# A change to a kernel

A Trainium2 kernel in raw Bass. Each change is traced through the code before it is run; then its result is given, and at the end why.

## The inputs

From the reference program:

~~~python
kernel_name = 'mk_adaln_attn_ffn_d1_seqx_r4_317c47'
~~~

The reference program's inputs, by name, type and shape:

~~~text
x: float32 [16, 256, 256]
cond_1024: float32 [16, 256]
L0_cond_w_q: float32 [256, 256]
L0_cond_b_q: float32 [256]
L0_cond_w_k: float32 [256, 256]
L0_cond_b_k: float32 [256]
L0_cond_w_v: float32 [256, 256]
L0_cond_b_v: float32 [256]
L0_cond_w_o: float32 [256, 256]
L0_cond_b_o: float32 [256]
L0_cond_w_f1: float32 [256, 1024]
L0_cond_b_f1: float32 [1024]
L0_cond_w_f2: float32 [1024, 256]
L0_cond_b_f2: float32 [256]
L0_cond_w_ada: float32 [256, 1536]
L0_cond_b_ada: float32 [1536]
L0_attn_wq: float32 [256, 256]
L0_attn_wk: float32 [256, 256]
L0_attn_wv: float32 [256, 256]
L0_attn_wgq: float32 [256, 128]
L0_attn_wgk: float32 [256, 128]
L0_attn_wgv: float32 [256, 128]
L0_attn_r_out_w: float32 [128, 256]
L0_attn_gate_local_w: float32 [16, 16]
L0_attn_gate_remote_w: float32 [16, 16]
L0_attn_w_out: float32 [256, 256]
L0_cond2_weight: float32 [256, 256]
L0_ffn_Wg: float32 [4, 256]
L0_ffn_bg: float32 [4]
L0_ffn_Wi: float32 [1024, 256]
L0_ffn_Wo: float32 [256, 1024]
L0_ffn_A: float32 [4, 4, 256]
L0_ffn_B: float32 [4, 1024, 4]
~~~

## The kernel

This version passes the check below. Parts that the changes do not touch are left out, as marked.

~~~python
import math
from contextlib import ExitStack
import numpy as np
import concourse.bass as bass
from concourse import mybir
F32 = mybir.dt.float32
F32R = mybir.dt.float32r
BF16 = mybir.dt.bfloat16
I32 = mybir.dt.int32
ALU = mybir.AluOpType
ACT = mybir.ActivationFunctionType
AX = mybir.AxisListType
NB, S, D, FF = 16, 256, 256, 1024
NT = 2 * NB
EPS = 1e-7
TMAX = float(np.float32(1.0 - 1e-5))
CL = math.atanh(TMAX)
def _beta(a, b):
    return math.exp(math.lgamma(a) + math.lgamma(b) - math.lgamma(a + b))
RT = _beta(8, 0.5) / _beta(128, 0.5)
class Lane:
    def __init__(self, nc, ctx, name, limit=16000):
        self.nc, self.ctx, self.name, self.limit = nc, ctx, name, limit
        self.ops, self.count, self.turn = [], limit, 0
    def put(self, fn, *after, mark=True):
        token = None
        if mark:
            if self.count >= self.limit:
                self.sem = self.ctx.enter_context(self.nc.semaphore(f"s_{self.name}{self.turn}"))
                self.turn += 1
                self.count = 0
            self.count += 1
            token = (self.sem, self.count)
        self.ops.append((fn, flat(after), token))
        return token
    def dma(self, fn, sem, value, *after):
        self.ops.append((fn, flat(after), (sem, 16)))
        return (sem, value)
    def play(self, eng):
        seen = {}
        for fn, after, token in self.ops:
            for sem, value in after:
                if seen.get(sem.name, 0) < value:
                    seen[sem.name] = value
                    eng.wait_ge(sem, value)
            ins = fn(eng)
            if token is not None:
                ins.then_inc(token[0], 16 if token[1] == 16 and "d_" in token[0].name else 1)
def flat(x):
    if x is None:
        return []
    if isinstance(x, tuple) and len(x) == 2 and isinstance(x[1], int) and not isinstance(x[0], (tuple, list)):
        return [x]
    return [t for y in x for t in flat(y)]
class Ring:
    def __init__(self, tiles):
        self.tiles, self.free = tiles, [(None, i) for i in range(len(tiles))]
    def take(self):
        assert self.free, "no tile is free"
        over, i = self.free.pop(0)
        return self.tiles[i], over, i
    def give(self, i, *over):
        self.free.append((flat(over), i))
def grab(ring):
    while not ring.free:
        yield
    return ring.take()
def weave(*gens):
    live = [[g, n, 0] for g, n in gens if g is not None]
    counts = []
    while live:
        live.sort(key=lambda s: (s[2] + 1) / s[1])
        s = live[0]
        try:
            next(s[0])
            s[2] += 1
        except StopIteration:
            counts.append((s[0].__name__, s[2]))
            live.remove(s)
    return counts
def program(nc, A, out, nb=NB, taps=None):
    ctx = ExitStack()
    with ctx:
        def sb(name, shape, dt=F32):
            return ctx.enter_context(nc.sbuf_tensor(name, shape, dt))
        pe, act, dve, pool, sp = (Lane(nc, ctx, n) for n in ("pe", "act", "dve", "pool", "sp"))
        loads = {}
        def load(name, dst, src, lane=sp, *after):
            sem = ctx.enter_context(nc.semaphore(f"d_{name}"))
            loads[name] = lane.dma(lambda e: e.dma_start(dst, src), sem, 16, *after)
            return loads[name]
        S2 = Ring([ctx.enter_context(nc.psum_tensor(f"pS{i}", [128, 1024], F32)) for i in range(2)])
        PO = Ring([ctx.enter_context(nc.psum_tensor("pO", [128, 512], F32))])
        G = Ring([ctx.enter_context(nc.psum_tensor(f"pG{i}", [128, 512], F32)) for i in range(3)])
        X = sb("X", [128, NT, D])
        X1 = X
        XR = [sb(f"XR{i}", [128, 2, D]) for i in range(2)]
# ... lines 98 to 101 left out
        zselr = sb("zselr", [128, 24])
# ... lines 103 to 110 left out
        GG = sb("GG", [128, 2, 258])
# ... lines 112 to 114 left out
        wout = sb("wout", [128, 2, D])
# ... lines 116 to 129 left out
        FR = sb("FR", [128, 8192])
        FA = sb("FA", [128, 12800])
        frp, fap = [0], [0]
        FW = sb("FW", [128, 3072])
        SQ = sb("SQ", [128, 2, 768])
        fwp = [0]
        def cut(arena, ptr, *shape):
            n = int(np.prod(shape))
            a = arena[:, ptr[0]:ptr[0] + n]
            ptr[0] += n
            assert ptr[0] <= arena.shape[1], (ptr, arena.shape)
            names = "abcdef"[:len(shape)]
            if len(shape) == 1:
                return a
            kw = {names[i]: shape[i] for i in range(1, len(shape))}
            return a.rearrange(f"p ({' '.join(names)}) -> p {' '.join(names)}", **kw)
        def bc(ap, n):
            shape = list(ap.shape)
            return ap.unsqueeze(len(shape)).broadcast_to(shape + [n])
        def chain(lane, fns, *after):
            tok = after
            for fn in fns:
                tok = lane.put(fn, tok)
                yield tok
        def need(kind, b):
            while b >= 0 and (kind, b) not in T:
                yield
        def ts(o, i, s1, s2, op0, op1=None):
            if op1 is None:
                return lambda e: e.tensor_scalar(o, i, s1, None, op0)
            return lambda e: e.tensor_scalar(o, i, s1, s2, op0, op1)
        def tt(o, a, b, op):
            return lambda e: e.tensor_tensor(o, a, b, op)
        def stt(o, a, s, b, op0, op1):
            return lambda e: e.scalar_tensor_tensor(out=o, in0=a, scalar=s, in1=b, op0=op0, op1=op1)
        def red(o, i, op=ALU.add, negate=False):
            return lambda e: e.tensor_reduce(o, i, AX.X, op, negate=negate)
        def rsqrt(x, y, a, b):
            fns = [ts(a.bitcast(I32), x.bitcast(I32), 1, None, ALU.logical_shift_right),
                   ts(y.bitcast(I32), a.bitcast(I32), -1.0, float(0x5F3759DF), ALU.mult, ALU.add)]
            for _ in range(3):
                fns += [tt(a, y, y, ALU.mult), stt(b, a, -0.5, x, ALU.mult, ALU.mult),
                        stt(y, b, 1.5, y, ALU.add, ALU.mult)]
            return fns
        def mm(o, lhsT, rhs, start, stop, *after, mark=False):
            return pe.put(lambda e: e.matmul(o, lhsT, rhs, start=start, stop=stop, skip_group_check=True),
                          *after, mark=mark)
        def tr(o, i, *after, mark=False):
            return pe.put(lambda e: e.transpose(o, i, ident[:, :]), *after, mark=mark)
        def acopy(o, i, *after):
            return act.put(lambda e: e.activation(o, i, ACT.Copy), *after)
        turn = [0]
        def evac(o, i, *after):
            turn[0] += 1
            if turn[0] % 3 == 0:
                return dve.put(lambda e: e.tensor_copy(o, i), *after)
            return acopy(o, i, *after)
        wqkv, bqkv, wo, bo = (cut(FW, fwp, *n) for n in ((2, 768), (768,), (2, D), (D,)))
        xv = A["x"].rearrange("b (t p) d -> p (b t) d", p=128)
# ... lines 189 to 231 left out
        load("WoT", WoT[:, :, :], A["WoT"].rearrange("(c p) n -> p c n", p=128))
        def ln_prep(mean, var, ss, r, n, *after):
            a, b, y, t, z, p, q, m = (lp[:, i, 0:n] for i in range(8))
            yield from chain(dve, [
                tt(a, mean, mean, ALU.mult), tt(a, a, var, ALU.add),
                ts(ss, a, 256.0, 0.0, ALU.mult, ALU.add), ts(z, ss, EPS * EPS, None, ALU.max)], *after)
            yield from chain(dve, rsqrt(z, y, a, b), dve_last())
            yield from chain(dve, [tt(t, z, y, ALU.mult), ts(t, t, TMAX, None, ALU.min),
                                   ts(q, t, -1.0, 1.0, ALU.mult, ALU.add)], dve_last())
            yield from chain(dve, [lambda e: e.reciprocal(b, q), stt(q, t, 1.0, b, ALU.add, ALU.mult)], dve_last())
            tok = act.put(lambda e: e.activation(p, q, ACT.Ln), dve_last())
            yield from chain(dve, [
                tt(z, t, t, ALU.mult), ts(a, z, 1.0 / 11, None, ALU.mult),
                stt(a, a, 1.0 / 9, z, ALU.add, ALU.mult), stt(a, a, 1.0 / 7, z, ALU.add, ALU.mult),
                stt(a, a, 1.0 / 5, z, ALU.add, ALU.mult), stt(a, a, 1.0 / 3, z, ALU.add, ALU.mult),
                stt(a, a, 1.0, t, ALU.add, ALU.mult), ts(m, t, 0.25, None, ALU.is_lt),
                stt(a, p, -0.5, a, ALU.mult, ALU.add), tt(a, a, m, ALU.mult),
                stt(a, p, 0.5, a, ALU.mult, ALU.add), tt(q, a, y, ALU.mult),
                tt(a, q, q, ALU.mult), tt(a, a, var, ALU.mult), ts(z, a, 1e-6, None, ALU.add)], dve_last(), tok)
            yield from chain(dve, rsqrt(z, y, a, b), dve_last())
            yield from chain(dve, [tt(r, q, y, ALU.mult)], dve_last())
        def dve_last():
            return (dve.sem, dve.count)
        def act_last():
            return (act.sem, act.count)
        def pool_last():
            return (pool.sem, pool.count)
        T = {}
# ... lines 260 to 266 left out
        NN = 2 * nb
# ... lines 268 to 270 left out
        def P_(t):
            return loads[t]
# ... lines 273 to 276 left out
        t1 = pool.put(lambda e: e.memset(w1T[:, :, 257:258], 0.0))
        tb = pool.put(lambda e: e.tensor_copy(w1T[:, :, 256:257], b1c.unsqueeze(2)), P_("b1c"))
        consts = pool_last()
        bank, over, gi = G.take()
# ... lines 281 to 291 left out
        bank, over, gi = G.take()
# ... lines 293 to 308 left out
        bank, over, gi = G.take()
# ... lines 310 to 323 left out
        t1 = dve.put(ts(ysT[:, :, :], condT[:, :, :], 1.0 / 16, None, ALU.mult), P_("cond"))
# ... lines 325 to 327 left out
        bank, over, gi = G.take()
# ... lines 329 to 339 left out
        t1 = dve.put(lambda e: e.tensor_copy(Bh[:, :].bitcast(F32R), Bf[:, :]), [P_(f"B{r}") for r in range(8)])
# ... lines 341 to 349 left out
        QsT = [cut(FR, frp, 8, 256) for _ in range(2)]
        KsT = [cut(FR, frp, 8, 256) for _ in range(2)]
        PT = Ring([cut(FA, fap, 1024) for _ in range(4)])
        mT = cut(FA, fap, 2, 256)
        tT = cut(FA, fap, 2, 256)
        HL = cut(FA, fap, 2, 16, 4, 16)
        Vg = [cut(FA, fap, 2, 16, 32) for _ in range(2)]
        U = cut(FA, fap, 2, 768)
        OT = cut(FA, fap, 4, 256)
        O = cut(FA, fap, 2, 256)
        xn = cut(FA, fap, 2, 256)
        JK = sb("JK", [128, 2, 256])
        Z = sb("Z", [128, 2, 256])
        UO = sb("UO", [128, 2, 256])
# ... lines 364 to 370 left out
        ph1 = [setup_done, T["vg", 1], [P_(k) for k in ("wqkv", "bqkv", "wo", "bo")]]
        def s_mod(b, src, mean, r, sh, base, *after):
            for t in range(2):
                i = 2 * b + t
# ... lines 375 to 401 left out
        def s_qkv(b):
# ... lines 403 to 409 left out
            for t in range(2):
# ... lines 411 to 432 left out
                yield
            T["mTread", 1, b] = t1
            hf = [red(h_s[:, :, 48:51], h_s[:, :, 0:48].rearrange("p t (g h) -> p t g h", g=3)),
                  ts(h_s[:, :, 0:51], h_s[:, :, 0:51], EPS * EPS, None, ALU.max)]
            hf += rsqrt(h_s[:, :, 0:51], h_y[:, :, 0:51], h_a[:, :, 0:51], h_b[:, :, 0:51])
            hf += [ts(h_a[:, :, 48:51], h_y[:, :, 48:51], CL, 1.0, ALU.mult, ALU.min),
                   ts(h_a[:, :, 48:51], h_a[:, :, 48:51], RT, None, ALU.mult)]
            yield from chain(dve, hf, [T["hss", b, t] for t in range(2)], T.get(("hread", b - 1)))
            for t in range(2):
                tk = dve.put(stt(h_b[:, t, 0:48].rearrange("p (g h) -> p g h", g=3),
                                 h_y[:, t, 0:48].rearrange("p (g h) -> p g h", g=3), CL,
                                 bc(h_a[:, t, 48:51], 16), ALU.mult, ALU.min), dve_last())
            T["hf", b] = tk
            yield
            vg = Vg[b % 2]
            for t in range(2):
                uv = U[:, t, :].rearrange("p (h d) -> p h d", d=16)
                tv = dve.put(tt(vg[:, t, :, 0:16], uv[:, 32:48], bc(h_b[:, t, 32:48], 16), ALU.mult), tk,
                             T.get(("pv", b - 2)))
                yield
                tq = dve.put(tt(uv[:, 0:32], uv[:, 0:32], bc(h_b[:, t, 0:32], 16), ALU.mult), tk)
                yield
                for g in range(2):
                    ug = uv[:, 16 * g:16 * g + 16].unsqueeze(2).broadcast_to([128, 16, 2, 16])
                    hi, lo = hilo(HL[:, g], g)
                    th = pool.put(lambda e, hi=hi, ug=ug: e.tensor_copy(hi, ug), tq, T.get(("hlread", g)))
                    yield
                    T["hl", g] = dve.put(tt(lo, ug, HL[:, g, :, 0, :].unsqueeze(2).broadcast_to([128, 16, 2, 16]),
                                            ALU.subtract), th, T.get(("hlread", g)))
                    yield
                    yield from stack(HL[:, g], 8, (QsT, KsT)[g][b % 2], t, T["hl", g], T.get(("scores", b - 2)))
# ... lines 464 to 467 left out
            T["Uread", b] = T["hl", 1]
        def hilo(v, kind):
            v = v.bitcast(F32R)
            return (v[:, :, 0:2, :], v[:, :, 2:4, :]) if kind == 0 else (v[:, :, 0:4:2, :], v[:, :, 1:4:2, :])
        def stack(hl, npair, dst, t, ready, war):
# ... lines 473 to 483 left out
            T["stdone"] = [act_last(), dve_last()]
        def s_att(b):
            q_, k_, vg = QsT[b % 2], KsT[b % 2], Vg[b % 2]
            ready = T["st", b]
            pend = []
            for p in range(8):
                ps, over, si = yield from grab(S2)
                for j in range(2):
                    for kt in range(2):
                        tp = mm(ps[:, 512 * j + 256 * kt:512 * j + 256 * kt + 256],
                                k_[64 * j:64 * j + 64, p, 128 * kt:128 * kt + 128].bitcast(F32R),
                                q_[64 * j:64 * j + 64, p, :].bitcast(F32R), True, True, over, ready, mark=j + kt == 2)
                yield
                pt, over, pi = yield from grab(PT)
                tk = act.put(lambda e, pt=pt, ps=ps: e.activation(pt, ps[:, :], ACT.Exp, scale=0.25), tp, over)
                S2.give(si, tk)
                pend.append((pt, pi, tk))
                yield
                if p == 7:
                    T["scores", b] = tp
                if p % 2 == 1:
                    g = p // 2
                    if g % 2 == 0:
                        po, oover, oi = yield from grab(PO)
                    for kt in range(2):
                        for j in range(4):
                            pt, pi, tk = pend[j // 2]
                            h = 4 * g + j
                            tp = mm(po[32 * j:32 * j + 32, 256 * (g % 2):256 * (g % 2) + 256], vg[:, kt, h, :],
                                    pt[:, 512 * (j % 2) + 256 * kt:512 * (j % 2) + 256 * kt + 256], kt == 0, kt == 1,
                                    oover, tk, T["Vg", b], pend[1][2], mark=kt == 1 and j == 3)
                        yield
                    for pt, pi, tk in pend:
                        PT.give(pi, tp)
                    pend = []
                    T["pv", b] = tp
                    if g % 2 == 1:
                        yield from need("OTread", b - 1)
                        tk = evac(OT[:, g - 1:g + 1, :], po[:, :].rearrange("p (a n) -> p a n", a=2), tp,
                                  T.get(("OTread", b - 1)))
                        PO.give(oi, tk)
                        T["OT", b, g // 2] = tk
                        yield
        def s_out(b):
            ready = [T["OT", b, 0], T["OT", b, 1]]
            for t in range(2):
# ... lines 530 to 589 left out
        def finish(b, half, src, ssx, dst, tu):
# ... lines 591 to 634 left out
            for t in range(2):
# ... lines 636 to 638 left out
                yield
                T["x1", b, t] = dve.put(stt(o, Z[:, t, :], sm[:, r0 + 20, t:t + 1], o, ALU.mult, ALU.add), t1)
                yield
            T["Zread",] = T["finsm",] = T["x1", b, 1]
        JK2 = sb("JK2", [128, 2, 256])
        JD = sb("JD", [128, 256])
        mv2 = sb("mv2", [128, NT, 2])
        info = []
        for b in range(nb + 2):
            info.append(weave((s_att(b - 1) if 1 <= b <= nb else None, 28),
                              (s_qkv(b) if b < nb else None, 70),
                              (s_out(b - 2) if b >= 2 else None, 110)))
        program.info1 = info[min(2, len(info) - 1)]
        for _ in ln_prep(mv2[:, 0:NN, 0], mv2[:, 0:NN, 1], ssX1[:, 0:NN], rX1[:, 0:NN], NN, dve_last()):
            pass
        pe_end = pe.put(lambda e: e.matmul(bank[0:2, 100:102], ident[:, 0:2], ident[:, 0:2], start=True, stop=True),
                        dve_last(), [f[0] for f in G.free if f[0]])
        ph2 = [pe_end, dve_last(), act_last(), pool_last()]
        G.free = [(flat([f[0], ph2]), f[1]) for f in G.free]
        if taps is not None and taps.get("stop") == 1:
            return finish_up(nc, ctx, (pe, act, dve, pool, sp), loads, taps, dict(X1=X1), ph2)
        fap[0], frp[0], fwp[0] = 0, 0, 0
        QsT = [cut(FR, frp, 8, 256) for _ in range(2)]
        KsT = [cut(FR, frp, 8, 256) for _ in range(2)]
        GR = sb("GR", [128, 1536])
        GQsT = GR[:, 0:1024].rearrange("p (a n) -> p a n", a=4)
        GKsT = GR[:, 1024:1536].rearrange("p (a n) -> p a n", a=4)
        NMT = sb("NMT", [128, 256])
        PT = Ring([cut(FA, fap, 1024) for _ in range(4)])
        PT.free = [(ph2, i) for i in range(4)]
        Vg = [cut(FA, fap, 2, 16, 32) for _ in range(2)]
        GV = [cut(FA, fap, 8, 32) for _ in range(2)]
        HLs = [cut(FA, fap, 16, 4, 16) for _ in range(2)]
        OT = cut(FA, fap, 4, 256)
        OTL = cut(FA, fap, 2, 256)
        OO = cut(FA, fap, 2, 256)
        xsT = cut(FA, fap, 2, 256)
        zT = cut(FA, fap, 2, 256)
        h0p = cut(FA, fap, 2, 128)
        UG = cut(FA, fap, 2, 258)
        RL = JK2[:, 0, :].rearrange("p (t n) -> p t n", t=2)
# ... lines 680 to 683 left out
        H = R2
        h0T = cut(FW, fwp, 2, 256)
        HT = cut(FW, fwp, 8, 128)
# ... lines 687 to 689 left out
        RW = SQ[:, 0, 512:768]
        LW = SQ[:, 1, 512:768].rearrange("p (t s a d) -> p t s a d", t=2, s=2, a=4)
        MO = [0, 320, 640, 768]
        for v in range(2):
            pool.put(lambda e, m=Vg[v]: e.memset(m, 0.0), ph2)
            a_ = pool.put(lambda e, v=v: e.memset(GV[v], 0.0), ph2)
        pool.put(lambda e: e.memset(h0p, 0.0), ph2)
        pool.put(lambda e: e.memset(nmhl, 0.0), ph2)
        for v in range(2):
            pool.put(lambda e, m=Vg[v]: e.memset(m[:, :, :, 16:17], 1.0), a_)
            pool.put(lambda e, v=v: e.memset(GV[v][:, :, 16:17], 1.0), a_)
        init2 = [ph2, pool_last(), [P_(k) for k in ("wr", "wout", "w2c", "wrt", "bg", "ltm", "wat", "wgkv", "b2")]]
        for k in [k for k in T if isinstance(k, tuple) and k[0] in ("xnT", "mTread", "sm0", "hlread", "Uread", "Zread",
                                                                   "UOread", "finsm", "scores", "pv", "OTread")]:
            T.pop(k)
        outs = []
        def maskmm(o, off, n, rep, over):
            rhs = maskb[:, off:off + n]
            if rep > 1:
                rhs = rhs.unsqueeze(1).broadcast_to([128, rep, n])
                o = o.rearrange("p (r n) -> p r n", r=rep)
            return mm(o, identb[:, :], rhs, True, False, over, init2)
        def f32r(a):
            return a.bitcast(F32R)
        def b_ffn(b):
            yield from s_mod(b, X, mv2[:, :, 0], rX1, 6, 2, init2)
            mb, mgi, tk, tp = T["mbank"]
            for t in range(2):
                bank, over, gi = yield from grab(G)
                for c in range(2):
                    tp = mm(bank[:, 0:258], mT[:, c, 128 * t:128 * t + 128], GG[:, c, :], c == 0, c == 1, over,
                            T["mT", 2, b], mark=c == 1)
                tu = acopy(UG[:, t, :], bank[:, 0:258], tp, T.get(("UGread", b - 1)))
                G.give(gi, tu)
                yield
                tq = dve.put(lambda e, t=t, mb=mb: e.tensor_tensor_reduce(
                    out=JD[:, :], in0=mb[:, 256 * t:256 * t + 256], in1=UG[:, t, 0:256], scale=1.0, scalar=0.0,
                    op0=ALU.mult, op1=ALU.add, accum_out=sm[:, 1, t:t + 1]), tu, tk, dve_last())
                yield
            G.give(mgi, [tk, tq])
            z, y, a, c_, q, k = (sm[:, i, :] for i in (2, 3, 4, 5, 6, 7))
            yield from chain(dve, [ts(z, sm[:, 0, :], EPS * EPS, None, ALU.max)] + rsqrt(z, y, a, c_)
                             + [ts(y, y, CL, 1.0, ALU.mult, ALU.min), tt(q, sm[:, 1, :], y, ALU.mult),
                                stt(q, UG[:, :, 256], 2.0, q, ALU.mult, ALU.add), tt(q, q, y, ALU.mult),
                                ts(q, q, b1w2[:, 256:257], EPS * EPS, ALU.add, ALU.max)]
                             + rsqrt(q, z, a, c_)
                             + [ts(z, z, CL, 1.0, ALU.mult, ALU.min), tt(k, z, y, ALU.mult)], T["mss", 2, b], tq)
            ck = T["sm0", 2, b] = T["UGread", b] = dve_last()
            bank, over, gi = yield from grab(G)
            for t in range(2):
                for c in range(2):
                    tp = mm(bank[:, 256 * t:256 * t + 256], mT[:, c, 128 * t:128 * t + 128], W12[:, c, :], c == 0, c == 1,
                            over, mark=t + c == 2)
            T["mTread", 2, b] = tp
            yield
            for t in range(2):
                t1 = dve.put(stt(UO[:, t, :], b1w2[:, 0:256], sm[:, 2, t:t + 1], b2[:, :], ALU.mult, ALU.add), ck,
                             P_("b2"), T.get(("UOread",)))
                yield
                tu = dve.put(stt(UO[:, t, :], bank[:, 256 * t:256 * t + 256], sm[:, 7, t:t + 1], UO[:, t, :],
                                 ALU.mult, ALU.add), t1, tp)
                yield
            G.give(gi, tu)
            yield from finish(b, 1, X, ssX1, X, tu)
        hlturn = [0]
        def split(src, n, kind, ready):
            v = hlturn[0] % 2
            hlturn[0] += 1
            hl = HLs[v][:, 0:n]
            hi, lo = hilo(hl, kind)
            sv = src.rearrange("p (h d) -> p h d", d=16).unsqueeze(2).broadcast_to([128, n, 2, 16])
            th = acopy(hi, sv, ready, T.get(("hlread", v)))
            yield
            tl = dve.put(tt(lo, sv, hl[:, :, 0, :].unsqueeze(2).broadcast_to([128, n, 2, 16]), ALU.subtract), th)
            yield
            return hl, v, tl
        def b_proj(b):
            hx = [X[:, 2 * b + t, :] for t in range(2)]
            bank, over, gi = yield from grab(G)
            for t in range(2):
                for c in range(2):
                    tp = tr(bank[:, 256 * c + 128 * t:256 * c + 128 * t + 128], hx[t][:, 128 * c:128 * c + 128], over,
                            T["x1", b, t], mark=t + c == 2)
            te = evac(h0T, bank[:, :].rearrange("p (c n) -> p c n", c=2), tp, T.get(("h0read", b - 1)))
            G.give(gi, te)
            yield
            for c in range(2):
                tp_ = dve.put(red(h0p[:, c, 0:64], h0T[:, c, :].rearrange("p (n k) -> p n k", k=4)), te, init2,
                              T.get(("h0read", b - 1)))
                yield
            bank, over, gi = yield from grab(G)
            for c in range(2):
                tp = mm(bank[:, 0:256], h0p[:, c, :], wgkv[:, c, :], c == 0, c == 1, over, tp_, mark=c == 1)
            yield
            tg = acopy(GV[b % 2][:, :, 0:16], bank[:, 128:256].rearrange("p (h d) -> p h d", d=16), tp,
                       T.get(("pvl", b - 2)))
            yield
            hl, v, tl = yield from split(bank[:, 0:128], 8, 1, tp)
            G.give(gi, [tl, tg])
            yield from need("lsc", b - 1)
            yield from stack(hl, 4, GKsT, 0, tl, T.get(("lsc", b - 1)))
            T["hlread", v] = T["stackT"]
            for t in range(2):
                ba, over, ga = yield from grab(G)
                for c in range(2):
                    tp = mm(ba[:, :], h0T[:, c, 128 * t:128 * t + 128], wat[:, c, 0:512], c == 0, c == 1, over, te,
                            mark=c == 1)
                yield
                tl = None
                for g in range(2):
                    hl, v, tl = yield from split(ba[:, 256 * g:256 * g + 256], 16, g, [tp, tl])
                    if g == 1:
                        G.give(ga, tl)
                    yield from stack(hl, 8, (QsT, KsT)[g][b % 2], t, tl, T.get(("scores", b - 2)))
                    T["hlread", v] = T["stackT"]
                bb, over, gb_ = yield from grab(G)
                for c in range(2):
                    tp = mm(bb[:, 0:416], h0T[:, c, 128 * t:128 * t + 128], wat[:, c, 512:928], c == 0, c == 1, over, te,
                            mark=c == 1)
                yield
                tv = dve.put(lambda e, t=t, bb=bb: e.tensor_copy(Vg[b % 2][:, t, :, 0:16],
                                                                 bb[:, 0:256].rearrange("p (h d) -> p h d", d=16)),
                             tp, T.get(("pv", b - 2)))
                yield
                yield from need("gtread", b - 2)
                tg2 = act.put(lambda e, t=t, bb=bb: e.activation(gt[b % 2][:, t, :], bb[:, 384:416], ACT.Exp, scale=-1.0),
                              tv, T.get(("gtread", b - 2)))
                yield
                hl, v, tl = yield from split(bb[:, 256:384], 8, 0, [tp, tv])
                G.give(gb_, [tl, tg2, tv])
                yield from stack(hl, 4, GQsT, t, tl, T.get(("lsc", b - 1)))
                T["hlread", v] = T["stackT"]
            T["h0read", b] = tp
            T["proj", b] = [act_last(), dve_last()]
            g_ = gt[b % 2]
            yield from chain(dve, [ts(g_, g_, 1.0, None, ALU.add), lambda e: e.reciprocal(g_, g_)], tg2)
            T["gt", b] = dve_last()
        def b_att(b):
            q_, k_, vg, gv = QsT[b % 2], KsT[b % 2], Vg[b % 2], GV[b % 2]
            sem = ctx.enter_context(nc.semaphore(f"d_xr{b}"))
            T["xr", b] = sp.dma(lambda e: e.dma_start(XR[b % 2][:, :, :], xv[:, 2 * b:2 * b + 2, :]), sem, 16,
                                T.get(("out", b - 2)))
            ready = T["proj", b]
            def sc(o, lk, lsl, rk, rsl, h, start, stop, *after, mark=False):
                r = 64 * (h % 2)
                return mm(o, f32r(lk[r:r + 64, h // 2, lsl]), f32r(rk[r:r + 64, h // 2, rsl]), start, stop, *after,
                          mark=mark)
            war = T.get(("nmT", b - 1))
            jobs = [("a", 0), ("a", 8)] + [("b", 4 * i) for i in range(4)] + [("l", 0)]
            for kind, h0 in jobs:
                ps, over, si = yield from grab(S2)
                for i in range(2):
                    pb = ps[:, 512 * i:512 * i + 512]
                    if kind == "a":
                        maskmm(pb, MO[0], 128, 4, over)
                        for j in range(4):
                            tp = sc(pb[:, 128 * j:128 * j + 128], q_, slice(0, 128), k_, slice(0, 128), h0 + i + 2 * j,
                                    False, True, ready, mark=j == 3)
                        o, i_ = nm[:, 0, h0 + i:h0 + 8:2], pb.rearrange("p (h n) -> p h n", h=4)
                    elif kind == "b":
                        maskmm(pb[:, 0:384], MO[0] + 128, 192, 2, over)
                        for j in range(2):
# ... lines 852 to 863 left out
                    yield
                    tk = dve.put(red(o, i_, ALU.max, negate=True), tp, T.get(("nmhl", b - 1)))
                    yield
                S2.give(si, tk)
            n2 = nm.unsqueeze(2).broadcast_to([128, 2, 2, 24])
            th = dve.put(lambda e: e.tensor_copy(f32r(nmhl[:, :, :, 0:24]), n2), tk, war, init2)
            yield
            tl = dve.put(tt(f32r(nmhl[:, :, :, 24:48]), n2, nmhl[:, :, :, 0:24], ALU.subtract), th)
            T["nmhl", b] = tl
            bank, over, gi = yield from grab(G)
            for t in range(2):
                tp = tr(bank[:, 128 * t:128 * t + 128], nmhl[:, t].rearrange("p r n -> p (r n)"), over, tl, mark=t == 1)
            T["nmT", b] = tp
            tn = dve.put(lambda e, bank=bank: e.tensor_copy(f32r(NMT[:, :]), bank[:, 0:256]), tp,
                         T.get(("sTdone", b - 1)))
            G.give(gi, tn)
            yield
            def sub(o, h, qs, *after):
                r = 64 * (h % 2)
                return mm(o, f32r(zselr[r:r + 48, h:h + 1]).broadcast_to([48, 128]), f32r(NMT[r:r + 48, qs]), False, False,
                          *after)
            po, oover, oi = yield from grab(PO)
            for g in range(2):
                ps, over, si = yield from grab(S2)
                for i in range(2):
                    maskmm(ps[:, 512 * i:512 * i + 512], MO[3], 256, 2, over)
                    for j in range(2):
                        h = 4 * g + i + 2 * j
                        o = ps[:, 512 * i + 256 * j:512 * i + 256 * j + 256]
                        sub(o, 16 + h, slice(0, 256), tn)
                        tp = sc(o, GKsT, slice(0, 128), GQsT, slice(0, 256), h, False, True, mark=i + j == 2)
                    yield
                pt, over, pi = yield from grab(PT)
                tk = act.put(lambda e, pt=pt, ps=ps: e.activation(pt, ps[:, :], ACT.Exp, scale=0.25), tp, over)
                S2.give(si, tk)
                yield
                T["lsc", b] = tp
                for j in range(4):
                    tp = mm(po[32 * j:32 * j + 32, 256 * g:256 * g + 256], gv[:, 4 * g + j, :],
                            pt[:, 512 * (j % 2) + 256 * (j // 2):512 * (j % 2) + 256 * (j // 2) + 256], True,
                            True, oover, tk, mark=j == 3)
                PT.give(pi, tp)
                T["pvl", b] = tp
                yield
            yield from need("OTread", b - 1)
            tk = evac(OTL, po[:, :].rearrange("p (a n) -> p a n", a=2), tp, T.get(("OTread", b - 1)))
            PO.give(oi, tk)
            pend = []
            for p in range(8):
# ... lines 913 to 931 left out
                if p % 2 == 1:
# ... lines 933 to 936 left out
                    for kt in range(2):
                        for j in range(4):
# ... lines 939 to 942 left out
                            tp = mm(o, vg[:, kt, 4 * g + j, :], r, kt == 0, kt == 1, oover, pend[1][2],
                                    mark=kt == 1 and j == 3)
                        yield
                    for pt, pi, tk in pend:
# ... lines 947 to 949 left out
                    if g % 2 == 1:
                        yield from need("OTread", b - 1)
                        tk = evac(OT[:, g - 1:g + 1, :], po[:, :].rearrange("p (a n) -> p a n", a=2), tp,
                                  T.get(("OTread", b - 1)))
                        PO.give(oi, tk)
                        yield
            T["OT2", b] = [act_last(), dve_last()]
            yield
        def b_out(b):
            ready = T["OT2", b]
            xr = XR[b % 2]
            gl, gr = gt[b % 2][:, :, 0:16], gt[b % 2][:, :, 16:32]
            for t in range(2):
                bank, over, gi = yield from grab(G)
                for g in range(2):
                    tp = tr(bank[:, 128 * g:128 * g + 128], OTL[:, g, 128 * t:128 * t + 128], over, ready, mark=g == 1)
                bv = bank[:, 0:256].rearrange("p (h n) -> p h n", n=32)
                yield
                tk = dve.put(lambda e, t=t, bv=bv: e.reciprocal(k_a[:, t, 0:8], bv[:, :, 16]), tp)
                yield
                tr_ = dve.put(tt(RL[:, t, :].rearrange("p (h d) -> p h d", d=16), bv[:, :, 0:16], bc(k_a[:, t, 0:8], 16),
                                 ALU.mult), tk, T.get(("RLread",)))
                G.give(gi, tr_)
                yield
# ... lines 974 to 988 left out
            for t in range(2):
                tp = tr(bank[:, 128 * t:128 * t + 128], RL[:, t, :], over, tr_, mark=t == 1)
            T["RLread",] = tp
            te = evac(rT, bank[:, 0:256], tp, T.get(("rTread",)))
            G.give(gi, te)
            yield
            bank, over, gi = yield from grab(G)
            for t in range(2):
                tp = mm(bank[:, 256 * t:256 * t + 256], rT[:, 128 * t:128 * t + 128], wr[:, :], True, True, over, te,
                        mark=t == 1)
            T["rTread",] = tp
            yield
            for t in range(2):
                bv = bank[:, 256 * t:256 * t + 256].rearrange("p (h d) -> p h d", d=16)
                t1 = dve.put(tt(xsT[:, t, :].rearrange("p (h d) -> p h d", d=16), bv, bc(gr[:, t, :], 16), ALU.mult), tp,
                             T.get(("xsread",)))
                yield
                to = dve.put(tt(OO[:, t, :], OO[:, t, :], xsT[:, t, :], ALU.add), t1)
                yield
            T["gtread", b] = to
            G.give(gi, to)
            bank, over, gi = yield from grab(G)
            for t in range(2):
                for c in range(2):
                    tp = tr(bank[:, 256 * c + 128 * t:256 * c + 128 * t + 128], OO[:, t, 128 * c:128 * c + 128], over, to,
                            mark=t + c == 2)
            T["OOread",] = tp
            te = evac(xsT, bank[:, :].rearrange("p (c n) -> p c n", c=2), tp, to, T.get(("xsread",)))
            G.give(gi, te)
            yield
            bank, over, gi = yield from grab(G)
            for t in range(2):
                for c in range(2):
                    tp = mm(bank[:, 256 * t:256 * t + 256], xsT[:, c, 128 * t:128 * t + 128], wout[:, c, :], c == 0,
                            c == 1, over, te, mark=t + c == 2)
            yield
            tx = dve.put(tt(xr[:, :, :], xr[:, :, :], bank[:, :].rearrange("p (t n) -> p t n", t=2), ALU.add), tp,
                         T["xr", b])
            G.give(gi, tx)
            yield
            bank, over, gi = yield from grab(G)
            for t in range(2):
                for c in range(2):
                    tq = tr(bank[:, 256 * c + 128 * t:256 * c + 128 * t + 128], xr[:, t, 128 * c:128 * c + 128], over, tx,
                            mark=t + c == 2)
            yield
            for c in range(2):
                te = act.put(lambda e, c=c, bank=bank: e.activation(xsT[:, c, :], bank[:, 256 * c:256 * c + 256], ACT.Copy,
                                                                    scale=ysT[:, c, b:b + 1]), tq, tp)
                yield
            G.give(gi, te)
            bank, over, gi = yield from grab(G)
            for oc in range(2):
# ... lines 1042 to 1058 left out
            rv = bank[:, 0:40].rearrange("p (t n) -> p t n", t=2)
            def w(i, *shape):
                a = RW[:, i:i + int(np.prod(shape))]
                if len(shape) == 1:
                    return a
                names = "abc"[:len(shape)]
                return a.rearrange(f"p ({' '.join(names)}) -> p {' '.join(names)}",
                                   **{names[i]: shape[i] for i in range(1, len(shape))})
# ... lines 1067 to 1096 left out
            for t in range(2):
# ... lines 1098 to 1140 left out
                yield
                tx = dve.put(stt(xr[:, t, :], bank[:, 0:256], w12[:, t, 0:1], xr[:, t, :], ALU.mult, ALU.add), tp, tx, tq)
                G.give(gi, tx)
                yield
            T["zread",] = tp
            T["rwread",] = tx
            sem = ctx.enter_context(nc.semaphore(f"d_out{b}"))
            T["out", b] = sp.dma(lambda e, xr=xr: e.dma_start(
                out[b].rearrange("(t p) d -> p t d", p=128), xr[:, :, :]), sem, 16, tx)
            outs.append(T["out", b])
            yield
        def b_first(b):
            yield from b_ffn(b)
            yield from b_proj(b)
        LT = sb("LT", [128, 128])
        for b in range(nb + 2):
            info = weave((b_att(b - 1) if 1 <= b <= nb else None, 80),
                         (b_first(b) if b < nb else None, 150),
                         (b_out(b - 2) if b >= 2 else None, 110))
        program.info2 = info
        sp.ops.append((lambda e: e.nop(), flat(outs), None))
        run_lanes(nc, ctx, (pe, act, dve, pool, sp))
def finish_up(nc, ctx, lanes, loads, taps, bufs, done):
    pe, act, dve, pool, sp = lanes
    n = 0
    for name, ap in taps["out"]:
        sem = ctx.enter_context(nc.semaphore(f"d_tap{name}"))
        src = bufs[name]
        n += 1
        tok = sp.dma(lambda e, ap=ap, src=src: e.dma_start(ap, src[:]), sem, 16, done)
        sp.ops.append((lambda e: e.nop(), flat(tok), None))
    run_lanes(nc, ctx, lanes)
def run_lanes(nc, ctx, lanes):
    pe, act, dve, pool, sp = lanes
    block = ctx.enter_context(nc.Block())
    @block.tensor
    def _(e):
        pe.play(e)
    @block.scalar
    def _(e):
        act.play(e)
    @block.vector
    def _(e):
        dve.play(e)
    @block.gpsimd
    def _(e):
        pool.play(e)
    @block.sync
    def _(e):
        sp.play(e)
def _inputs(inp):
    f = lambda k: np.asarray(inp[k])
    T_ = lambda a: np.ascontiguousarray(a.T)
# ... lines 1194 to 1196 left out
    def allow(m):
        return np.where(m, np.float32(0), neg).astype(np.float32)
# ... lines 1199 to 1235 left out
_OUT = (NB, S, D)
def kernel(**inputs):
    import concourse.bacc as _bacc
    from concourse.bass_utils import run_bass_kernel_spmd as _run
    nc = _bacc.Bacc("TRN2", target_bir_lowering=False, num_devices=1)
    arrays, args = {}, {}
    for name, a in _inputs(inputs).items():
        arrays[f"in_{name}"] = a
        args[name] = nc.dram_tensor(f"in_{name}", a.shape, F32, kind="ExternalInput").ap()
    o = nc.dram_tensor("out_0", _OUT, F32, kind="ExternalOutput").ap()
    program(nc, args, o)
    r = _run(nc, [arrays], core_ids=[0])
    return r.results[0]["out_0"]
~~~

## The check

Each version is built for the chip and then run in the instruction-level simulator with its race detector on. The run must end, and the outputs must be finite and agree with the reference within bounds. A version can fail by a data race, a semaphore race, a deadlock, NaN or inf, wrong values, a read of memory that it has not written, or a refusal by the build. The simulator fills memory that was never written with NaN and refuses most reads of bytes that still belong to an earlier tile.

## Change 1, to the kernel above

~~~diff
--- before.py
+++ after.py
@@ -19,10 +19,16 @@
     return math.exp(math.lgamma(a) + math.lgamma(b) - math.lgamma(a + b))
 RT = _beta(8, 0.5) / _beta(128, 0.5)
 class Lane:
-    def __init__(self, nc, ctx, name, limit=16000):
+    done, latest = {}, 0
+    def __init__(self, nc, ctx, name, usual=100, limit=16000):
+        self.free, self.usual = 0, usual
         self.nc, self.ctx, self.name, self.limit = nc, ctx, name, limit
         self.ops, self.count, self.turn = [], limit, 0
-    def put(self, fn, *after, mark=True):
+    def put(self, fn, *after, mark=True, cost=None):
+        after = flat(after)
+        start = max([self.free] + [Lane.done.get((s.name, v), 0) + 70 for s, v in after])
+        self.free = start + (self.usual if cost is None else cost)
+        Lane.latest = max(Lane.latest, self.free)
         token = None
         if mark:
             if self.count >= self.limit:
@@ -31,7 +37,8 @@
                 self.count = 0
             self.count += 1
             token = (self.sem, self.count)
-        self.ops.append((fn, flat(after), token))
+            Lane.done[self.sem.name, self.count] = self.free
+        self.ops.append((fn, after, token))
         return token
     def dma(self, fn, sem, value, *after):
         self.ops.append((fn, flat(after), (sem, 16)))
@@ -63,27 +70,45 @@
         self.free.append((flat(over), i))
 def grab(ring):
     while not ring.free:
-        yield
+        yield None
+    when = max([Lane.done.get((t[0].name, t[1]), 0) for t in flat(ring.free[0][0])] + [0])
+    yield when - 100
+    while not ring.free:
+        yield None
     return ring.take()
-def weave(*gens):
-    live = [[g, n, 0] for g, n in gens if g is not None]
-    counts = []
+def weave(*threads):
+    start = max([0] + [Lane.latest])
+    live = [[start, i, g, False] for i, g in enumerate(threads)]
+    idle = 0
     while live:
-        live.sort(key=lambda s: (s[2] + 1) / s[1])
+        live.sort(key=lambda x: x[:2])
         s = live[0]
+        Lane.latest = 0
         try:
-            next(s[0])
-            s[2] += 1
+            hint = next(s[2])
         except StopIteration:
-            counts.append((s[0].__name__, s[2]))
-            live.remove(s)
-    return counts
+            live.pop(0)
+            idle = 0
+            continue
+        if Lane.latest:
+            s[0], s[3], idle = Lane.latest, False, 0
+        elif isinstance(hint, (int, float)) and hint > s[0]:
+            s[0], s[3] = hint, False
+        elif isinstance(hint, (int, float)):
+            idle = 0
+        else:
+            idle += 1
+            assert idle < 50 * len(live), "the stages wait for each other"
+            s[3] = True
+            s[0] = max(s[0], min([x[0] for x in live if not x[3]] or [s[0]])) + 1
 def program(nc, A, out, nb=NB, taps=None):
     ctx = ExitStack()
     with ctx:
         def sb(name, shape, dt=F32):
             return ctx.enter_context(nc.sbuf_tensor(name, shape, dt))
-        pe, act, dve, pool, sp = (Lane(nc, ctx, n) for n in ("pe", "act", "dve", "pool", "sp"))
+        pe, act, dve, pool, sp = (
+            Lane(nc, ctx, *n) for n in (("pe", 100), ("act", 400), ("dve", 300), ("pool", 1200), ("sp", 0)))
+        Lane.done, Lane.latest = {}, 0
         loads = {}
         def load(name, dst, src, lane=sp, *after):
             sem = ctx.enter_context(nc.semaphore(f"d_{name}"))
@@ -149,8 +174,18 @@
         def chain(lane, fns, *after):
             tok = after
             for fn in fns:
-                tok = lane.put(fn, tok)
-                yield tok
+                tok = lane.put(fn, tok, cost=110)
+                yield
+        def size(ap):
+            return int(np.prod(ap.shape[1:]))
+        def thread(fn, name, before, *free):
+            for b in range(nb):
+                if before:
+                    yield from need(before, b)
+                for kind, lag in free:
+                    yield from need(kind, b - lag)
+                yield from fn(b)
+                T[name, b] = True
         def need(kind, b):
             while b >= 0 and (kind, b) not in T:
                 yield
@@ -172,8 +207,10 @@
                         stt(y, b, 1.5, y, ALU.add, ALU.mult)]
             return fns
         def mm(o, lhsT, rhs, start, stop, *after, mark=False):
+            passes = 4 if rhs.dtype == F32 else 1
+            cost = max(passes * size(rhs), 128 * passes) / 2.4 / (4 if lhsT.shape[-1] == 32 else 1)
             return pe.put(lambda e: e.matmul(o, lhsT, rhs, start=start, stop=stop, skip_group_check=True),
-                          *after, mark=mark)
+                          *after, mark=mark, cost=cost)
         def tr(o, i, *after, mark=False):
             return pe.put(lambda e: e.transpose(o, i, ident[:, :]), *after, mark=mark)
         def acopy(o, i, *after):
@@ -445,6 +482,7 @@
             T["hf", b] = tk
             yield
             vg = Vg[b % 2]
+            yield from need("A", b - 2)
             for t in range(2):
                 uv = U[:, t, :].rearrange("p (h d) -> p h d", d=16)
                 tv = dve.put(tt(vg[:, t, :, 0:16], uv[:, 32:48], bc(h_b[:, t, 32:48], 16), ALU.mult), tk,
@@ -643,12 +681,7 @@
         JK2 = sb("JK2", [128, 2, 256])
         JD = sb("JD", [128, 256])
         mv2 = sb("mv2", [128, NT, 2])
-        info = []
-        for b in range(nb + 2):
-            info.append(weave((s_att(b - 1) if 1 <= b <= nb else None, 28),
-                              (s_qkv(b) if b < nb else None, 70),
-                              (s_out(b - 2) if b >= 2 else None, 110)))
-        program.info1 = info[min(2, len(info) - 1)]
+        weave(thread(s_qkv, "Q", None), thread(s_att, "A", "Q"), thread(s_out, "O", "A"))
         for _ in ln_prep(mv2[:, 0:NN, 0], mv2[:, 0:NN, 1], ssX1[:, 0:NN], rX1[:, 0:NN], NN, dve_last()):
             pass
         pe_end = pe.put(lambda e: e.matmul(bank[0:2, 100:102], ident[:, 0:2], ident[:, 0:2], start=True, stop=True),
@@ -699,7 +732,7 @@
             pool.put(lambda e, m=Vg[v]: e.memset(m[:, :, :, 16:17], 1.0), a_)
             pool.put(lambda e, v=v: e.memset(GV[v][:, :, 16:17], 1.0), a_)
         init2 = [ph2, pool_last(), [P_(k) for k in ("wr", "wout", "w2c", "wrt", "bg", "ltm", "wat", "wgkv", "b2")]]
-        for k in [k for k in T if isinstance(k, tuple) and k[0] in ("xnT", "mTread", "sm0", "hlread", "Uread", "Zread",
+        for k in [k for k in T if isinstance(k, tuple) and k[0] in ("x1", "xnT", "mTread", "sm0", "hlread", "Uread", "Zread",
                                                                    "UOread", "finsm", "scores", "pv", "OTread")]:
             T.pop(k)
         outs = []
@@ -781,6 +814,7 @@
             for c in range(2):
                 tp = mm(bank[:, 0:256], h0p[:, c, :], wgkv[:, c, :], c == 0, c == 1, over, tp_, mark=c == 1)
             yield
+            yield from need("L", b - 2)
             tg = acopy(GV[b % 2][:, :, 0:16], bank[:, 128:256].rearrange("p (h d) -> p h d", d=16), tp,
                        T.get(("pvl", b - 2)))
             yield
@@ -796,6 +830,7 @@
                             mark=c == 1)
                 yield
                 tl = None
+                yield from need("L", b - 2)
                 for g in range(2):
                     hl, v, tl = yield from split(ba[:, 256 * g:256 * g + 256], 16, g, [tp, tl])
                     if g == 1:
@@ -824,16 +859,20 @@
             g_ = gt[b % 2]
             yield from chain(dve, [ts(g_, g_, 1.0, None, ALU.add), lambda e: e.reciprocal(g_, g_)], tg2)
             T["gt", b] = dve_last()
-        def b_att(b):
-            q_, k_, vg, gv = QsT[b % 2], KsT[b % 2], Vg[b % 2], GV[b % 2]
+        def sc(o, lk, lsl, rk, rsl, h, start, stop, *after, mark=False):
+            r = 64 * (h % 2)
+            return mm(o, f32r(lk[r:r + 64, h // 2, lsl]), f32r(rk[r:r + 64, h // 2, rsl]), start, stop, *after, mark=mark)
+        def sub(o, h, qs, *after):
+            r = 64 * (h % 2)
+            return mm(o, f32r(zselr[r:r + 48, h:h + 1]).broadcast_to([48, 128]), f32r(NMT[r:r + 48, qs]), False, False,
+                      *after)
+        def b_max(b):
+            q_, k_ = QsT[b % 2], KsT[b % 2]
+            yield from need("E", b - 2)
             sem = ctx.enter_context(nc.semaphore(f"d_xr{b}"))
             T["xr", b] = sp.dma(lambda e: e.dma_start(XR[b % 2][:, :, :], xv[:, 2 * b:2 * b + 2, :]), sem, 16,
                                 T.get(("out", b - 2)))
             ready = T["proj", b]
-            def sc(o, lk, lsl, rk, rsl, h, start, stop, *after, mark=False):
-                r = 64 * (h % 2)
-                return mm(o, f32r(lk[r:r + 64, h // 2, lsl]), f32r(rk[r:r + 64, h // 2, rsl]), start, stop, *after,
-                          mark=mark)
             war = T.get(("nmT", b - 1))
             jobs = [("a", 0), ("a", 8)] + [("b", 4 * i) for i in range(4)] + [("l", 0)]
             for kind, h0 in jobs:
@@ -874,14 +913,14 @@
             for t in range(2):
                 tp = tr(bank[:, 128 * t:128 * t + 128], nmhl[:, t].rearrange("p r n -> p (r n)"), over, tl, mark=t == 1)
             T["nmT", b] = tp
+            yield from need("L", b - 1)
             tn = dve.put(lambda e, bank=bank: e.tensor_copy(f32r(NMT[:, :]), bank[:, 0:256]), tp,
                          T.get(("sTdone", b - 1)))
             G.give(gi, tn)
             yield
-            def sub(o, h, qs, *after):
-                r = 64 * (h % 2)
-                return mm(o, f32r(zselr[r:r + 48, h:h + 1]).broadcast_to([48, 128]), f32r(NMT[r:r + 48, qs]), False, False,
-                          *after)
+            T["tn", b] = tn
+        def b_loc(b):
+            q_, k_, vg, gv, tn = QsT[b % 2], KsT[b % 2], Vg[b % 2], GV[b % 2], T["tn", b]
             po, oover, oi = yield from grab(PO)
             for g in range(2):
                 ps, over, si = yield from grab(S2)
@@ -897,7 +936,8 @@
                 tk = act.put(lambda e, pt=pt, ps=ps: e.activation(pt, ps[:, :], ACT.Exp, scale=0.25), tp, over)
                 S2.give(si, tk)
                 yield
-                T["lsc", b] = tp
+                if g == 1:
+                    T["lsc", b] = tp
                 for j in range(4):
                     tp = mm(po[32 * j:32 * j + 32, 256 * g:256 * g + 256], gv[:, 4 * g + j, :],
                             pt[:, 512 * (j % 2) + 256 * (j // 2):512 * (j % 2) + 256 * (j // 2) + 256], True,
@@ -955,7 +995,7 @@
                         yield
             T["OT2", b] = [act_last(), dve_last()]
             yield
-        def b_out(b):
+        def b_mix(b):
             ready = T["OT2", b]
             xr = XR[b % 2]
             gl, gr = gt[b % 2][:, :, 0:16], gt[b % 2][:, :, 16:32]
@@ -1000,32 +1040,34 @@
             yield
             for t in range(2):
                 bv = bank[:, 256 * t:256 * t + 256].rearrange("p (h d) -> p h d", d=16)
-                t1 = dve.put(tt(xsT[:, t, :].rearrange("p (h d) -> p h d", d=16), bv, bc(gr[:, t, :], 16), ALU.mult), tp,
-                             T.get(("xsread",)))
-                yield
-                to = dve.put(tt(OO[:, t, :], OO[:, t, :], xsT[:, t, :], ALU.add), t1)
-                yield
-            T["gtread", b] = to
+                t1 = dve.put(tt(JK2[:, t, :].rearrange("p (h d) -> p h d", d=16), bv, bc(gr[:, t, :], 16), ALU.mult), tp)
+                yield
+                to = dve.put(tt(OO[:, t, :], OO[:, t, :], JK2[:, t, :], ALU.add), t1)
+                yield
+            T["gtread", b] = T["RLread",] = T["rTread",] = to
             G.give(gi, to)
             bank, over, gi = yield from grab(G)
             for t in range(2):
                 for c in range(2):
                     tp = tr(bank[:, 256 * c + 128 * t:256 * c + 128 * t + 128], OO[:, t, 128 * c:128 * c + 128], over, to,
                             mark=t + c == 2)
+            te = evac(OO, bank[:, :].rearrange("p (c n) -> p c n", c=2), tp, to)
+            G.give(gi, te)
+            yield
+            bank, over, gi = yield from grab(G)
+            for t in range(2):
+                for c in range(2):
+                    tp = mm(bank[:, 256 * t:256 * t + 256], OO[:, c, 128 * t:128 * t + 128], wout[:, c, :], c == 0,
+                            c == 1, over, te, mark=t + c == 2)
             T["OOread",] = tp
-            te = evac(xsT, bank[:, :].rearrange("p (c n) -> p c n", c=2), tp, to, T.get(("xsread",)))
-            G.give(gi, te)
-            yield
-            bank, over, gi = yield from grab(G)
-            for t in range(2):
-                for c in range(2):
-                    tp = mm(bank[:, 256 * t:256 * t + 256], xsT[:, c, 128 * t:128 * t + 128], wout[:, c, :], c == 0,
-                            c == 1, over, te, mark=t + c == 2)
             yield
             tx = dve.put(tt(xr[:, :, :], xr[:, :, :], bank[:, :].rearrange("p (t n) -> p t n", t=2), ALU.add), tp,
                          T["xr", b])
             G.give(gi, tx)
-            yield
+            T["tx", b] = tx
+            yield
+        def b_moe(b):
+            xr, tx, tp = XR[b % 2], T["tx", b], T.get(("xsread",))
             bank, over, gi = yield from grab(G)
             for t in range(2):
                 for c in range(2):
@@ -1149,15 +1191,9 @@
                 out[b].rearrange("(t p) d -> p t d", p=128), xr[:, :, :]), sem, 16, tx)
             outs.append(T["out", b])
             yield
-        def b_first(b):
-            yield from b_ffn(b)
-            yield from b_proj(b)
         LT = sb("LT", [128, 128])
-        for b in range(nb + 2):
-            info = weave((b_att(b - 1) if 1 <= b <= nb else None, 80),
-                         (b_first(b) if b < nb else None, 150),
-                         (b_out(b - 2) if b >= 2 else None, 110))
-        program.info2 = info
+        weave(thread(b_ffn, "F", None), thread(b_proj, "P", "F"), thread(b_max, "M", "P"), thread(b_loc, "L", "M"),
+              thread(b_mix, "X", "L"), thread(b_moe, "E", "X"))
         sp.ops.append((lambda e: e.nop(), flat(outs), None))
         run_lanes(nc, ctx, (pe, act, dve, pool, sp))
 def finish_up(nc, ctx, lanes, loads, taps, bufs, done):
~~~

### Trace

1. Hunks in order.
   - `Lane`: a modelled clock (`free`, `usual`, `Lane.done`, `Lane.latest`) and a `cost` argument. Emitted waits and increments keep their form.
   - `grab`: yields a time hint before `take`. `weave`: picks threads by clock, and the barrier at the end of each `b` round goes.
   - `program`: lanes get usual costs. `chain` yields nothing, `size` and `thread` are new, and `mm` gets a cost.
   - `s_qkv`: `need("A", b - 2)` before Vg, HL and Qs/Ks.
   - Phase 1 weave: threads Q, A, O. `"x1"` joins the keys popped between phases.
   - `b_proj`: two `need("L", b - 2)`.
   - `b_att` splits into `b_max` (`need("E", b - 2)`, `need("L", b - 1)`, `T["tn", b]`) and `b_loc`; `T["lsc", b]` is set only at g == 1.
   - `b_out` splits into `b_mix` (scratch moves from xsT to JK2 and OO) and `b_moe`.
   - Phase 2 weave: threads F, P, M, L, X, E.

2. Can the new emission order make lanes wait in a cycle? Every `after` token comes from a `put` or `dma` already executed in Python, so each wait names an increment emitted earlier. Any such emission order has an acyclic wait graph. Semaphore counts stay one per marked op within a lane, and each `d_xr{b}` and `d_out{b}` is used once. No cycle and no shared count.

3. Do the weave's helpers fail in Python? For `ring.free[0][0]` equal to None, `flat` gives [], and `max([] + [0])` is 0. After the hint, `while not ring.free` is rechecked with no yield before `take`, so the assertion in `take` cannot fire. DMA tokens are missing from `Lane.done`, and `.get(..., 0)` covers that. A waiting thread is moved to one past the earliest non-waiting thread, where there is one, so idle counts of 50 per live thread likely arise only in a true stall.

4. Phase 1, first trips. Q(0) and Q(1) pass `need("A", -2)` and `need("A", -1)`. Q(2) stops before its Vg write until A(0) is done, so `T.get(("pv", 0))` and `T.get(("scores", 0))` exist when read. Without that line they could be None and the writes unordered. A(b) writes OT only after `need("OTread", b - 1)`, which O(b-1) sets. Middle trip: Q(8) needs A(6), which needs O(5) past its OT reads, so Q leads O by about three batches where it was two. U, h_s and mT belong to Q alone; Z, UO and `finsm` to O alone. Parts of `s_mod`, `s_out`, `finish` and `stack` are left out and are not guessed.

5. Phase 2, P against L and M. Qs/Ks and Vg have two slots. P(2) writes slot 0 after `need("L", 0)`, so `scores` and `pv` of batch 0 are final tokens. M(0) also reads Qs/Ks slot 0, but L(0) follows M(0) on the in-order TensorE lane, so a token from L(0) covers it. GKsT has one slot: P(1) waits on `need("lsc", 0)`. The old loop set `lsc` at g = 0 already; setting it at g == 1 makes the token cover heads 4 to 7. GQsT uses the same token. Closed.

6. NMT has one slot. M(b) copies into it after `need("L", b - 1)` and waits on `sTdone` of b-1, set in partly left out `b_loc` lines. L(b) reads NMT through `sub(..., tn)` with `tn = T["tn", b]`, and the next overwrite again needs L(b). nm and nmhl are M's own, guarded by `T["nmhl", b-1]` and `war`.

7. XR has two slots. M(2) issues the load into XR[0] after `need("E", 0)`, so `T["out", 0]` exists and is waited on. X(2) adds into XR[0] waiting on `T["xr", 2]`, and E(2) reads with `tx = T["tx", 2]`. The last trips, 14 and 15, follow the same parity.

8. X(b+1) may now run beside E(b). Does `b_mix` still touch xsT? It no longer writes it: the product goes to JK2 and the transposed OO goes back into OO. E alone writes xsT, after `tq` and `tp = T.get(("xsread",))`; that was the key guarding xsT before. For b = 0 the value is None and `flat` drops it.

9. RL is `JK2[:, 0, :]`. When t = 0 writes JK2[:, 0], has TensorE finished reading RL? The write waits on `tp` of the wr matmul, which waits on `te`, the evacuation of RL's transposes. Yes. JK2[:, 1] may be rT (its definition is left out); the same `tp` is marked at t == 1, after both reads of rT. The next RL and rT writes wait on `T["RLread",] = T["rTread",] = to`, the last DVE reader of JK2. The first-trip read of JK2 follows its write through `t1`.

10. OO in place: `evac(OO, ..., tp, to)` waits on all four transposes, marked at t + c == 2. Three (t, c) pairs come first, and only (1, 1) gives 2. The wout matmuls wait on `te`, and `T["OOread",]` is set after them, not at the transposes, so the next batch's OO write waits for the last reader. Indexing `OO[:, c, 128*t:...]` matches the `c n` layout. Operands are SBUF tiles plus one PSUM input for DVE, which is legal; the Trainium skill forbids only a second PSUM tensor input there.

11. Can three G banks stall the generators? P(b) holds one while waiting for L(b-2). M(b-1) may hold one waiting for the same L(b-2), and F may hold `mbank` and want a second. L(b-2) needs `OTread` of X(b-3), and X needs a G bank. If X(b-3) had not yet read OTL and OT, all would stall and the assertion would fire. How likely is that? M(b-1) takes its G bank only after seven S2 jobs with fourteen reductions, started after E(b-3). For b >= 3, E(b-3) follows all of X(b-3), so `OTread` of b-3 is already set whenever M(b-1) holds a bank. For b = 2, `OTread` of -1 is not needed. `need("E", b - 2)` breaks that cycle.

12. Remaining stall: P(b) holds `bb` waiting on `gtread` of b-2 with L(b-2) done. M(b-1) then has nothing to wait for at `need("L", b - 2)`. F and P hold two banks and one is left for X, E and M, whose printed code gives each bank back before the next grab. Whether left-out E or X lines hold two at once cannot be seen.

13. F(b+1) now runs beside P(b). F uses mT, UG, JD, sm, UO and rows of X for b+1; P uses h0T, h0p, HLs, gt and rows of X for b, after `T["x1", b, t]`. Stale phase 1 `x1` tokens are popped, and F(b) refills them before P(b) starts. Disjoint in the printed lines.

14. Weighing: no certain fault on the printed lines. The riskiest new access is the JK2 scratch over RL and rT, closed by `tp` on `t1` and by `T["RLread",] = T["rTread",] = to`. Next is G exhaustion, bounded by `need("E", b - 2)`. Left-out lines of E, X and the old `b_att` carry the residue, as a race on shared scratch or a bank stall. The forecast is a pass.

Verdict before the run: it passes the check (chance of passing: 71 in 100).

### Result

The version passed the check.

## Why change 1 passed

A near version failed with a data race:

~~~text
RaceCondition: Single-core race (core 0)
WRITE(GR) without proper synchronization with prior op READ(GR) which is PE instruction #2654, but this WRITE is only synchronized with PE instructions through #2651.
Prior Instruction I-3266 :  PE Matmult out=[dt.float32@pS1_set:[[1024, 128], [1, 256]]] in=[dt.float32r@GR_set+512:[[1536, 64], [1, 256]], dt.float32r@GR_set+1280:[[1536, 64], [1, 128]]] start_tensor_calc=False stop_tensor_calc=True tile_size=(64, 128) tile_position=(0, 0) 
[cut]
~~~

From that version to this one:

~~~diff
--- before.py
+++ after.py
@@ -937,5 +937,6 @@
                 S2.give(si, tk)
                 yield
-                T["lsc", b] = tp
+                if g == 1:
+                    T["lsc", b] = tp
                 for j in range(4):
                     tp = mm(po[32 * j:32 * j + 32, 256 * g:256 * g + 256], gv[:, 4 * g + j, :],
~~~

The place that broke in the near version was GR, which holds `GQsT` and `GKsT` with one slot each. `b_loc` reads both in two passes: h is 0 to 3 at g = 0 and 4 to 7 at g = 1. Its generator yields between passes, so `b_proj` of the next batch can be emitted there. Both `yield from need("lsc", b - 1)` and the token handed to `stack` depend on the key `T["lsc", b]`.

Setting it under `if g == 1:` makes the key appear only with the last score matmul, marked at `i+j == 2`. The Trainium skill states that matmuls complete in program order, so this token covers all earlier reads.

The near version sets the key at g = 0 too. The message's reader has GR offsets 512 and 1280, which are `GQsT` index 2 and `GKsT` index 2; from partition 0 that is h = 4, the first g = 1 head. The later write was ordered only through PE #2651, while the reader is #2654. The message does not name the writer; likely it is `stack`.

The old kernel also set the key in both passes. Likely its paced rounds placed g = 1 before the stack's emission; no wait enforced that.

The rule comes from the code and the message: in this kernel, an overwrite by another engine needs a token that covers the last reader.

On a chip. No chip run of this version is shown, and a pass in the simulator leaves that open.

The trace in hindsight. The forecast was right. Step 5 decided it: "setting it at g == 1 makes the token cover heads 4 to 7", and the near version's reader is head 4, the first of those. Step 10 is overbroad: the Trainium skill "forbids only a second PSUM tensor input" is false, since it also requires element-aligned starts; the operands shown do not offend on that. The counts recheck: seven jobs, fourteen reductions, three pairs before (1, 1). Step 14 ranked JK2 as the riskiest new access, but the near version shows `lsc` breaking. Steps 4, 6, 8, 10 and 12 leaned on left-out lines. The pass settles, for this simulated run, the doubts about a G bank stall and about races in the left-out lines of X and E.

To carry over. When fixed rounds become free-running generators, check that each key another generator waits on is set only after the last read of the single-slot buffer it guards, not after the first pass of a loop that yields.
